# A change to a kernel

A Trainium2 kernel in Tile. Each change is traced through the code before it is run; then its result is given, and at the end why.

## The inputs

The reference program's inputs, by name, type and shape:

~~~text
L0_attn_x: float32 [2, 1024, 512]
L0_attn_Wq: float32 [512, 512]
L0_attn_bq: float32 [512]
L0_attn_Wk: float32 [128, 512]
L0_attn_bk: float32 [128]
L0_attn_Wv: float32 [128, 512]
L0_attn_bv: float32 [128]
L0_attn_Wo: float32 [512, 512]
L0_attn_bo: float32 [512]
L0_ffn_gate_w: float32 [1408, 512]
L0_ffn_up_w: float32 [1408, 512]
L0_ffn_down_w: float32 [512, 1408]
L0_ffn_gate_s: float32 [1408]
L0_ffn_up_s: float32 [1408]
L0_ffn_down_s: float32 [512]
~~~

## The kernel

This version passes the check below.

~~~python
import math
import concourse.bass as bass
import concourse.tile as tile
from concourse import mybir
from concourse.masks import make_identity
F32 = mybir.dt.float32
AF = mybir.ActivationFunctionType
ALU = mybir.AluOpType
AX = mybir.AxisListType
PSUM = bass.MemoryType.PSUM
P = 128
B, T, D = 2, 1024, 512
HQ, HKV, HD = 32, 8, 16
G = HQ // HKV
E = 32
INTER = 1408
NT = T // P
NC = D // P
NF = INTER // P
W = D + 2 * HKV * HD
QK = D + HKV * HD
KV = D + HKV * HD
HALF = 512
NH = T // HALF
TH = HALF // P
SCALE = 1.0 / math.sqrt(HD)
EPS = 1e-5
TB = 512
NB = B * T // TB
TBT = TB // P
def attn_ffn_kernel(tc, x, wqkv, bqkv, wo, bo, rope, wg, wu, wd, gs, us, ds, out):
    nc = tc.nc
    def pool(name, bufs=1, **kw):
        return tc.alloc_tile_pool(name=name, bufs=bufs, **kw)
    base = pool("base")
    ident = base.tile([P, P], F32, name="ident")
    make_identity(nc, ident)
    epst = base.tile([P, 1], F32, name="epst")
    nc.vector.memset(epst, EPS)
    xr = []
    for b in range(B):
        xr_b = base.tile([P, NT, D], F32, name=f"xr{b}")
        xr.append(xr_b)
    dsb = base.tile([P, D], F32, name="dsb")
    gst = base.tile([P, NF], F32, name="gst")
    ust = base.tile([P, NF], F32, name="ust")
    ap1 = pool("ap1")
    ap2 = pool("ap2", 2)
    ap3 = pool("ap3", 3)
    qp1 = pool("qp1", side="right")
    qp2 = pool("qp2", 2, side="right")
    ps_a = pool("ps_a", 2, space=PSUM)
    ps_b = pool("ps_b", 2, space=PSUM)
    ps_v = pool("ps_v", 1, space=PSUM)
    ps_t = pool("ps_t", 1, space=PSUM)
    def load_x(b, t0, t1):
        nc.sync.dma_start(
            out=xr[b][:, t0:t1, :],
            in_=x[b, t0 * P : t1 * P, :].rearrange("(t p) d -> p t d", p=P),
        )
    wqkv_sb = qp1.tile([P, NC, W], F32, name="wqkv_sb")
    bqkv_sb = qp1.tile([P, W], F32, name="bqkv_sb")
    rope_sb = qp1.tile([P, NT, 2, HD], F32, name="rope_sb")
    rows = qp1.tile([P, NT, W], F32, name="rows")
    wo_sb = ap1.tile([P, NC, D], F32, name="wo_sb")
    bo_sb = ap1.tile([P, D], F32, name="bo_sb")
    load_x(0, 0, 1)
    for c in range(NC):
        nc.sync.dma_start(out=wqkv_sb[:, c, :], in_=wqkv[:, c, :])
    nc.sync.dma_start(out=bqkv_sb, in_=bqkv.to_broadcast([P, W]))
    nc.sync.dma_start(out=rope_sb, in_=rope)
    load_x(0, 1, 4)
    load_x(0, 4, 8)
    load_x(1, 0, 4)
    load_x(1, 4, 8)
    nc.sync.dma_start(out=wo_sb, in_=wo)
    nc.sync.dma_start(out=bo_sb, in_=bo.to_broadcast([P, D]))
    nc.sync.dma_start(out=dsb, in_=ds.to_broadcast([P, D]))
    nc.sync.dma_start(out=gst, in_=gs)
    nc.sync.dma_start(out=ust, in_=us)
    ka = ap1.tile([P, NT, G, E], F32, name="ka")
    nc.gpsimd.memset(ka, 1.0)
    qas, vas = [], []
    for i in range(2):
        qa = ap1.tile([P, NT, G, E], F32, name=f"qa{i}")
        nc.gpsimd.memset(qa, 0.0)
        qas.append(qa)
    for i in range(3):
        va = ap1.tile([P, NT, E], F32, name=f"va{i}")
        nc.gpsimd.memset(va, 1.0)
        vas.append(va)
    def transposed(src, dst):
        pt = ps_t.tile([P, 4, P], F32, tag="pt", name="pt")
        for c in range(4):
            nc.tensor.transpose(pt[:, c, :], src(c), ident)
        nc.scalar.copy(dst, pt)
    def qkv(b, t):
        xT = qp2.tile([P, NC, P], F32, tag="xT", name="xT")
        transposed(lambda c: xr[b][:, t, c * P : (c + 1) * P], xT)
        pq = ps_b.tile([P, 2, HALF], F32, tag="pb", name="pq")
        pq = pq.rearrange("p a n -> p (a n)")
        for n0, n1 in ((0, D), (D, W)):
            for c in range(NC):
                nc.tensor.matmul(
                    pq[:, n0:n1], xT[:, c, :], wqkv_sb[:, c, n0:n1], start=c == 0, stop=c == NC - 1
                )
        raw = qp2.tile([P, W], F32, tag="raw", name="raw")
        nc.vector.tensor_tensor(raw, pq[:, 0:W], bqkv_sb, ALU.add)
        nh = HQ + HKV
        heads = raw[:, 0:QK].rearrange("p (h d) -> p h d", d=HD)
        r1 = qp2.tile([P, nh, HD], F32, tag="r1", name="r1")
        r2 = qp2.tile([P, nh, HD], F32, tag="r2", name="r2")
        h2 = HD // 2
        nc.gpsimd.tensor_tensor(
            r1, heads, rope_sb[:, t, 0:1, :].to_broadcast([P, nh, HD]), ALU.mult
        )
        for to, fr in ((0, h2), (h2, 0)):
            nc.gpsimd.tensor_tensor(
                r2[:, :, to : to + h2],
                heads[:, :, fr : fr + h2],
                rope_sb[:, t, 1:2, to : to + h2].to_broadcast([P, nh, h2]),
                ALU.mult,
            )
        nc.vector.tensor_tensor(
            rows[:, t, 0:QK], r1.rearrange("p h d -> p (h d)"), r2.rearrange("p h d -> p (h d)"), ALU.add
        )
        nc.gpsimd.tensor_copy(rows[:, t, KV:W], raw[:, KV:W])
    units = [(b, g) for b in range(B) for g in range(HKV)]
    KT, QT, QBT, MX = {}, {}, {}, {}
    def prep_copies(u):
        g = units[u][1]
        nc.gpsimd.tensor_copy(
            ka[:, :, :, 0:HD],
            rows[:, :, D + g * HD : D + (g + 1) * HD].unsqueeze(2).to_broadcast([P, NT, G, HD]),
        )
        nc.gpsimd.tensor_copy(
            qas[u % 2][:, :, :, 0:HD],
            rows[:, :, g * G * HD : (g + 1) * G * HD].rearrange("p t (j d) -> p t j d", d=HD),
        )
        nc.gpsimd.tensor_copy(vas[u % 3][:, :, 0:HD], rows[:, :, KV + g * HD : KV + (g + 1) * HD])
        KT[u] = ap3.tile([P, T], F32, tag="KT", name=f"KT{u}")
        QT[u] = ap2.tile([P, T], F32, tag="QT", name=f"QT{u}")
    def turned(rows_of, to, half):
        transposed(
            lambda c: rows_of[:, half * TH + c, :, :].rearrange("p j e -> p (j e)"),
            to[:, half * HALF : (half + 1) * HALF].rearrange("p (c n) -> p c n", n=P),
        )
    def prep_turn(u, half):
        turned(ka, KT[u], half)
        turned(qas[u % 2], QT[u], half)
    def max_step(u, t, half, heads):
        if u not in MX:
            MX[u] = ap2.tile([P, NT, G, NH], F32, tag="mx", name=f"mx{u}")
        for j in heads:
            pa = ps_a.tile([P, HALF], F32, tag="pa", name="pa")
            nc.tensor.matmul(
                pa,
                QT[u][j * E : j * E + HD, t * P : (t + 1) * P],
                KT[u][j * E : j * E + HD, half * HALF : (half + 1) * HALF],
                start=True,
                stop=True,
            )
            nc.vector.tensor_reduce(MX[u][:, t, j, half : half + 1], pa, AX.X, ALU.max)
    def max_done(u, half):
        if half == 0:
            QBT[u] = ap2.tile([P, T], F32, tag="QBT", name=f"QBT{u}")
        ts = slice(half * TH, (half + 1) * TH)
        nc.vector.tensor_reduce(
            qas[u % 2][:, ts, :, HD], MX[u][:, ts, :, :], AX.X, ALU.max, negate=True
        )
        turned(qas[u % 2], QBT[u], half)
    def exp_step(u, qh, kc, pair, prob):
        pb = ps_b.tile([P, 2, HALF], F32, tag="pb", name="pb")
        for i in range(2):
            r = slice((2 * pair + i) * E, (2 * pair + i) * E + HD + 1)
            nc.tensor.matmul(
                pb[:, i, :],
                KT[u][r, kc * P : (kc + 1) * P],
                QBT[u][r, qh * HALF : (qh + 1) * HALF],
                start=True,
                stop=True,
            )
        nc.scalar.activation(prob[:, 2 * pair : 2 * pair + 2, :], pb, AF.Exp, scale=SCALE)
    def av_step(u, pv, kc, prob):
        for j in range(G):
            nc.tensor.matmul(
                pv[j * E : (j + 1) * E, :],
                vas[u % 3][:, kc, :],
                prob[:, j, :],
                start=kc == 0,
                stop=kc == NT - 1,
            )
    ATT = {}
    def normalise(u, qh, pv):
        b, g = units[u]
        if b not in ATT:
            ATT[b] = ap1.tile([P, NT, D], F32, tag="att", name=f"att{b}")
        o = ap2.tile([P, HALF], F32, tag="o", name="o")
        nc.vector.tensor_copy(o, pv)
        pt = ps_t.tile([P, TH, P], F32, tag="pt", name="pt")
        for c in range(TH):
            nc.tensor.transpose(pt[:, c, :], o[:, c * P : (c + 1) * P], ident)
        pt = pt.rearrange("p c (j e) -> p c j e", e=E)
        rec = ap2.tile([P, TH, G], F32, tag="rec", name="rec")
        nc.vector.reciprocal(rec, pt[:, :, :, HD])
        nc.vector.tensor_tensor(
            ATT[b][:, qh * TH : (qh + 1) * TH, g * G * HD : (g + 1) * G * HD].rearrange(
                "p c (j d) -> p c j d", d=HD
            ),
            pt[:, :, :, 0:HD],
            rec.unsqueeze(3).to_broadcast([P, TH, G, HD]),
            ALU.mult,
        )
    def stats(mv_t, row, p):
        st = p.tile([P, 6], F32, tag="st", name="st")
        nc.vector.bn_stats(st, row)
        nc.vector.bn_aggr(mv_t, st)
    def rstd(mv, p, n):
        sd = p.tile([P, n], F32, tag="sd", name="sd")
        nc.scalar.activation(sd, mv[:, :, 1], AF.Sqrt, bias=epst)
        rs = p.tile([P, n], F32, tag="rs", name="rs")
        nc.vector.reciprocal(rs, sd)
        return rs
    MV = {}
    def residual_bias(b):
        nc.gpsimd.tensor_tensor(
            xr[b], xr[b], bo_sb.unsqueeze(1).to_broadcast([P, NT, D]), ALU.add
        )
    def project(b, t):
        if b not in MV:
            MV[b] = ap2.tile([P, NT, 2], F32, tag="mv", name=f"mv{b}")
        attT = ap2.tile([P, NC, P], F32, tag="attT", name="attT")
        transposed(lambda c: ATT[b][:, t, c * P : (c + 1) * P], attT)
        py = ps_a.tile([P, D], F32, tag="pa", name="py")
        for c in range(NC):
            nc.tensor.matmul(py, attT[:, c, :], wo_sb[:, c, :], start=c == 0, stop=c == NC - 1)
        nc.vector.tensor_tensor(xr[b][:, t, :], py, xr[b][:, t, :], ALU.add)
        stats(MV[b][:, t, :], xr[b][:, t, :], ap2)
    def norm1(b):
        rs = rstd(MV[b], ap2, NT)
        for t in range(NT):
            nc.vector.tensor_scalar(
                xr[b][:, t, :],
                xr[b][:, t, :],
                MV[b][:, t, 0:1],
                rs[:, t : t + 1],
                ALU.subtract,
                ALU.mult,
            )
    def max_part(u, s):
        return [lambda hs=hs: max_step(u, s // NH, s % NH, hs) for hs in ((0, 1), (2, 3))]
    n_units = len(units)
    n_steps = NH * NT
    for t in range(NT):
        qkv(0, t)
    residual_bias(0)
    for u in (0, 1):
        prep_copies(u)
        for half in range(NH):
            prep_turn(u, half)
        if u == 0:
            for s in range(n_steps):
                for f in max_part(0, s):
                    f()
            max_done(0, 0)
    fp = wg_sb = wu_sb = None
    for u in range(n_units):
        b, g = units[u]
        for s in range(n_steps):
            qh, kc = divmod(s, NT)
            if kc == 0:
                pv = ps_v.tile([P, HALF], F32, tag="pv", name="pv")
                late = None
            beside = max_part(u + 1, s) if u + 1 < n_units else [lambda: None] * 2
            prob = ap2.tile([P, G, HALF], F32, tag="prob", name="prob")
            for pair in range(2):
                exp_step(u, qh, kc, pair, prob)
                beside[pair]()
            if late is not None:
                av_step(u, pv, *late)
            late = (kc, prob)
            if kc == NT - 1:
                av_step(u, pv, *late)
                normalise(u, qh, pv)
            if s == 1:
                max_done(u, 1)
            if s == NT and u + 1 < n_units:
                max_done(u + 1, 0)
            if g == HKV - 2 and b + 1 < B and 1 < s <= NT + 1:
                qkv(b + 1, s - 2)
                if s == NT + 1:
                    residual_bias(b + 1)
            if u + 2 < n_units:
                if s == NT + 2:
                    prep_copies(u + 2)
                if s in (NT + 3, NT + 5):
                    prep_turn(u + 2, (s - NT - 3) // 2)
            if g == 0 and b > 0 and s < NT - 1:
                project(b - 1, s)
                if s == NT - 2:
                    project(b - 1, NT - 1)
                    norm1(b - 1)
        if u == n_units - 3:
            qp2.release()
            qp1.release()
            fp = pool("fp", side="right")
            wg_sb = fp.tile([P, NC, INTER], F32, name="wg_sb")
            wu_sb = fp.tile([P, NC, INTER], F32, name="wu_sb")
            for c in range(NC):
                nc.sync.dma_start(out=wg_sb[:, c, :], in_=wg[:, c, :])
                nc.sync.dma_start(out=wu_sb[:, c, :], in_=wu[:, c, :])
    for t in range(NT):
        project(B - 1, t)
    norm1(B - 1)
    for p in (ps_t, ps_v, ps_b, ps_a, ap3, ap2, ap1):
        p.release()
    fp1 = pool("fp1")
    fp2 = pool("fp2", 2)
    ps_g = pool("ps_g", 2, space=PSUM)
    ps_u = pool("ps_u", 2, space=PSUM)
    ps_d = pool("ps_d", 2, space=PSUM)
    ps_x = pool("ps_x", 2, space=PSUM)
    wd_sb = fp1.tile([P, NF, D], F32, name="wd_sb")
    nc.sync.dma_start(out=wd_sb, in_=wd)
    def tokens(n, t):
        i = n * TBT + t
        return xr[i // NT][:, i % NT, :]
    def ffn_in(n):
        x1T = fp2.tile([P, NC, TB], F32, tag="x1T", name="x1T")
        for t in range(TBT):
            px = ps_x.tile([P, NC, P], F32, tag="px", name="px")
            for c in range(NC):
                nc.tensor.transpose(px[:, c, :], tokens(n, t)[:, c * P : (c + 1) * P], ident)
            nc.vector.tensor_copy(x1T[:, :, t * P : (t + 1) * P], px)
        return x1T
    def ffn_hidden(x1T, h, f):
        pg = ps_g.tile([P, TB], F32, tag="pg", name="pg")
        pu = ps_u.tile([P, TB], F32, tag="pu", name="pu")
        for w, p in ((wg_sb, pg), (wu_sb, pu)):
            for c in range(NC):
                nc.tensor.matmul(
                    p, w[:, c, f * P : (f + 1) * P], x1T[:, c, :], start=c == 0, stop=c == NC - 1
                )
        sg = fp2.tile([P, TB], F32, tag="sg", name="sg")
        nc.scalar.activation(sg, pg, AF.Sigmoid, scale=gst[:, f : f + 1])
        gg = fp2.tile([P, TB], F32, tag="gg", name="gg")
        nc.vector.scalar_tensor_tensor(gg, pg, gst[:, f : f + 1], sg, ALU.mult, ALU.mult)
        nc.vector.scalar_tensor_tensor(h[:, f, :], pu, ust[:, f : f + 1], gg, ALU.mult, ALU.mult)
    def ffn_out(n, h):
        mv = fp2.tile([P, TBT, 2], F32, tag="mv2", name="mv2")
        for t in range(TBT):
            pd = ps_d.tile([P, D], F32, tag="pd", name="pd")
            for f in range(NF):
                nc.tensor.matmul(
                    pd, h[:, f, t * P : (t + 1) * P], wd_sb[:, f, :], start=f == 0, stop=f == NF - 1
                )
            y = fp2.tile([P, D], F32, tag="y", name="y")
            nc.vector.tensor_tensor(y, pd, dsb, ALU.mult)
            nc.vector.tensor_tensor(tokens(n, t), y, tokens(n, t), ALU.add)
            stats(mv[:, t, :], tokens(n, t), fp2)
        rs = rstd(mv, fp2, TBT)
        for t in range(TBT):
            yo = fp2.tile([P, D], F32, tag="yo", name="yo")
            nc.vector.tensor_scalar(
                yo, tokens(n, t), mv[:, t, 0:1], rs[:, t : t + 1], ALU.subtract, ALU.mult
            )
            i = n * TBT + t
            nc.sync.dma_start(out=out[i // NT, (i % NT) * P : (i % NT + 1) * P, :], in_=yo)
    before = None
    x1T = ffn_in(0)
    for n in range(NB):
        h = fp2.tile([P, NF, TB], F32, tag="h", name="h")
        for f in range(NF):
            ffn_hidden(x1T, h, f)
            if f == 1 and before is not None:
                ffn_out(*before)
        before = (n, h)
        if n + 1 < NB:
            x1T = ffn_in(n + 1)
    ffn_out(*before)
    for p in (ps_x, ps_d, ps_u, ps_g, fp2, fp1, fp, base):
        p.release()
def _laid_out(i):
    import numpy as np
    def chunks(w):
        wt = np.asarray(w).T
        return np.ascontiguousarray(wt.reshape(-1, P, wt.shape[1]).transpose(1, 0, 2))
    qkv = [np.asarray(i[f"L0_attn_{k}"]) for k in ("Wq", "Wk", "Wv")]
    bias = [np.asarray(i[f"L0_attn_{k}"]) for k in ("bq", "bk", "bv")]
    inv = (1.0 / np.float32(10000.0) ** (np.arange(0, HD, 2, dtype=np.float32) / np.float32(HD))).astype(
        np.float32
    )
    ang = np.arange(T, dtype=np.float32)[:, None] * inv[None, :]
    cos, sin = np.cos(ang), np.sin(ang)
    rope = np.stack([np.concatenate([cos, cos], 1), np.concatenate([-sin, sin], 1)], 1)
    rope = rope.astype(np.float32).reshape(NT, P, 2, HD).transpose(1, 0, 2, 3)
    return {
        "x": np.asarray(i["L0_attn_x"]),
        "wqkv": chunks(np.concatenate(qkv, 0)),
        "bqkv": np.concatenate(bias)[None, :],
        "wo": chunks(i["L0_attn_Wo"]),
        "bo": np.asarray(i["L0_attn_bo"])[None, :],
        "rope": rope,
        "wg": chunks(i["L0_ffn_gate_w"]),
        "wu": chunks(i["L0_ffn_up_w"]),
        "wd": chunks(i["L0_ffn_down_w"]),
        "gs": np.asarray(i["L0_ffn_gate_s"]).reshape(NF, P).T,
        "us": np.asarray(i["L0_ffn_up_s"]).reshape(NF, P).T,
        "ds": np.asarray(i["L0_ffn_down_s"])[None, :],
    }
def kernel(**inputs):
    import numpy as np
    import concourse.bacc as bacc
    from concourse.bass_utils import run_bass_kernel_spmd
    nc = bacc.Bacc("TRN2", target_bir_lowering=False, num_devices=1)
    arrays, args = {}, []
    for name, a in _laid_out(inputs).items():
        a = np.ascontiguousarray(a)
        arrays[f"in_{name}_dram"] = a
        args.append(
            nc.dram_tensor(f"in_{name}_dram", a.shape, mybir.dt.from_np(a.dtype), kind="ExternalInput").ap()
        )
    args.append(nc.dram_tensor("out_0_dram", (B, T, D), F32, kind="ExternalOutput").ap())
    with tile.TileContext(nc) as tc:
        attn_ffn_kernel(tc, *args)
    r = run_bass_kernel_spmd(nc, [arrays], core_ids=[0])
    return r.results[0]["out_0_dram"]
~~~

## The check

Each version is built for the chip and then run in the instruction-level simulator with its race detector on. The run must end, and the outputs must be finite and agree with the reference within bounds. A version can fail by a data race, a semaphore race, a deadlock, NaN or inf, wrong values, a read of memory that it has not written, or a refusal by the build. The simulator fills memory that was never written with NaN and refuses most reads of bytes that still belong to an earlier tile. Tile gives a tile its slot at its first write; tiles of one tag take their slots in the order in which the code first writes them, while other ready work may be reordered; a deadlock over slots is found when the kernel is built.

## Change 1, to the kernel above

~~~diff
--- before.py
+++ after.py
@@ -49,8 +49,8 @@
     ap3 = pool("ap3", 3)
     qp1 = pool("qp1", side="right")
     qp2 = pool("qp2", 2, side="right")
-    ps_a = pool("ps_a", 2, space=PSUM)
-    ps_b = pool("ps_b", 2, space=PSUM)
+    ps_a = pool("ps_a", 3, space=PSUM)
+    ps_b = pool("ps_b", 3, space=PSUM)
     ps_v = pool("ps_v", 1, space=PSUM)
     ps_t = pool("ps_t", 1, space=PSUM)
     def load_x(b, t0, t1):
@@ -61,7 +61,7 @@
     wqkv_sb = qp1.tile([P, NC, W], F32, name="wqkv_sb")
     bqkv_sb = qp1.tile([P, W], F32, name="bqkv_sb")
     rope_sb = qp1.tile([P, NT, 2, HD], F32, name="rope_sb")
-    rows = qp1.tile([P, NT, W], F32, name="rows")
+    rows = [qp1.tile([P, NT, W], F32, name=f"rows{b}") for b in range(B)]
     wo_sb = ap1.tile([P, NC, D], F32, name="wo_sb")
     bo_sb = ap1.tile([P, D], F32, name="bo_sb")
     load_x(0, 0, 1)
@@ -94,22 +94,28 @@
         for c in range(4):
             nc.tensor.transpose(pt[:, c, :], src(c), ident)
         nc.scalar.copy(dst, pt)
+    XT, AT = {}, {}
+    def qkv_turn(b, t):
+        XT[b, t] = qp2.tile([P, NC, P], F32, tag="xT", name="xT")
+        transposed(lambda c: xr[b][:, t, c * P : (c + 1) * P], XT[b, t])
     def qkv(b, t):
-        xT = qp2.tile([P, NC, P], F32, tag="xT", name="xT")
-        transposed(lambda c: xr[b][:, t, c * P : (c + 1) * P], xT)
-        pq = ps_b.tile([P, 2, HALF], F32, tag="pb", name="pq")
-        pq = pq.rearrange("p a n -> p (a n)")
+        xT = XT.pop((b, t))
+        raw = qp2.tile([P, W], F32, tag="raw", name="raw")
         for n0, n1 in ((0, D), (D, W)):
+            pq = ps_a.tile([P, HALF], F32, tag="pa", name="pq")
             for c in range(NC):
                 nc.tensor.matmul(
-                    pq[:, n0:n1], xT[:, c, :], wqkv_sb[:, c, n0:n1], start=c == 0, stop=c == NC - 1
+                    pq[:, 0 : n1 - n0],
+                    xT[:, c, :],
+                    wqkv_sb[:, c, n0:n1],
+                    start=c == 0,
+                    stop=c == NC - 1,
                 )
-        raw = qp2.tile([P, W], F32, tag="raw", name="raw")
-        nc.vector.tensor_tensor(raw, pq[:, 0:W], bqkv_sb, ALU.add)
+            nc.vector.tensor_tensor(raw[:, n0:n1], pq[:, 0 : n1 - n0], bqkv_sb[:, n0:n1], ALU.add)
         nh = HQ + HKV
         heads = raw[:, 0:QK].rearrange("p (h d) -> p h d", d=HD)
-        r1 = qp2.tile([P, nh, HD], F32, tag="r1", name="r1")
-        r2 = qp2.tile([P, nh, HD], F32, tag="r2", name="r2")
+        r1 = qp1.tile([P, nh, HD], F32, tag="r1", name="r1")
+        r2 = qp1.tile([P, nh, HD], F32, tag="r2", name="r2")
         h2 = HD // 2
         nc.gpsimd.tensor_tensor(
             r1, heads, rope_sb[:, t, 0:1, :].to_broadcast([P, nh, HD]), ALU.mult
@@ -121,23 +127,28 @@
                 rope_sb[:, t, 1:2, to : to + h2].to_broadcast([P, nh, h2]),
                 ALU.mult,
             )
-        nc.vector.tensor_tensor(
-            rows[:, t, 0:QK], r1.rearrange("p h d -> p (h d)"), r2.rearrange("p h d -> p (h d)"), ALU.add
-        )
-        nc.gpsimd.tensor_copy(rows[:, t, KV:W], raw[:, KV:W])
+        nc.gpsimd.tensor_tensor(
+            rows[b][:, t, 0:QK],
+            r1.rearrange("p h d -> p (h d)"),
+            r2.rearrange("p h d -> p (h d)"),
+            ALU.add,
+        )
+        nc.gpsimd.tensor_copy(rows[b][:, t, KV:W], raw[:, KV:W])
     units = [(b, g) for b in range(B) for g in range(HKV)]
     KT, QT, QBT, MX = {}, {}, {}, {}
     def prep_copies(u):
-        g = units[u][1]
+        b, g = units[u]
         nc.gpsimd.tensor_copy(
             ka[:, :, :, 0:HD],
-            rows[:, :, D + g * HD : D + (g + 1) * HD].unsqueeze(2).to_broadcast([P, NT, G, HD]),
+            rows[b][:, :, D + g * HD : D + (g + 1) * HD].unsqueeze(2).to_broadcast([P, NT, G, HD]),
         )
         nc.gpsimd.tensor_copy(
             qas[u % 2][:, :, :, 0:HD],
-            rows[:, :, g * G * HD : (g + 1) * G * HD].rearrange("p t (j d) -> p t j d", d=HD),
-        )
-        nc.gpsimd.tensor_copy(vas[u % 3][:, :, 0:HD], rows[:, :, KV + g * HD : KV + (g + 1) * HD])
+            rows[b][:, :, g * G * HD : (g + 1) * G * HD].rearrange("p t (j d) -> p t j d", d=HD),
+        )
+        nc.gpsimd.tensor_copy(
+            vas[u % 3][:, :, 0:HD], rows[b][:, :, KV + g * HD : KV + (g + 1) * HD]
+        )
         KT[u] = ap3.tile([P, T], F32, tag="KT", name=f"KT{u}")
         QT[u] = ap2.tile([P, T], F32, tag="QT", name=f"QT{u}")
     def turned(rows_of, to, half):
@@ -145,12 +156,11 @@
             lambda c: rows_of[:, half * TH + c, :, :].rearrange("p j e -> p (j e)"),
             to[:, half * HALF : (half + 1) * HALF].rearrange("p (c n) -> p c n", n=P),
         )
-    def prep_turn(u, half):
-        turned(ka, KT[u], half)
-        turned(qas[u % 2], QT[u], half)
-    def max_step(u, t, half, heads):
+    def max_pair(u, s, heads):
+        t, half = divmod(s, NH)
         if u not in MX:
             MX[u] = ap2.tile([P, NT, G, NH], F32, tag="mx", name=f"mx{u}")
+        made = []
         for j in heads:
             pa = ps_a.tile([P, HALF], F32, tag="pa", name="pa")
             nc.tensor.matmul(
@@ -160,43 +170,55 @@
                 start=True,
                 stop=True,
             )
+            made.append((j, pa))
+        for j, pa in made:
             nc.vector.tensor_reduce(MX[u][:, t, j, half : half + 1], pa, AX.X, ALU.max)
-    def max_done(u, half):
+    def max_rows(u, half):
         if half == 0:
             QBT[u] = ap2.tile([P, T], F32, tag="QBT", name=f"QBT{u}")
         ts = slice(half * TH, (half + 1) * TH)
         nc.vector.tensor_reduce(
             qas[u % 2][:, ts, :, HD], MX[u][:, ts, :, :], AX.X, ALU.max, negate=True
         )
-        turned(qas[u % 2], QBT[u], half)
-    def exp_step(u, qh, kc, pair, prob):
-        pb = ps_b.tile([P, 2, HALF], F32, tag="pb", name="pb")
-        for i in range(2):
-            r = slice((2 * pair + i) * E, (2 * pair + i) * E + HD + 1)
+    def exp_pair(u, s, heads, prob):
+        qh, kc = divmod(s, NT)
+        made = []
+        for j in heads:
+            pb = ps_b.tile([P, HALF], F32, tag="pb", name="pb")
+            r = slice(j * E, j * E + HD + 1)
             nc.tensor.matmul(
-                pb[:, i, :],
+                pb,
                 KT[u][r, kc * P : (kc + 1) * P],
                 QBT[u][r, qh * HALF : (qh + 1) * HALF],
                 start=True,
                 stop=True,
             )
-        nc.scalar.activation(prob[:, 2 * pair : 2 * pair + 2, :], pb, AF.Exp, scale=SCALE)
-    def av_step(u, pv, kc, prob):
+            made.append((j, pb))
+        for j, pb in made:
+            nc.scalar.activation(prob[:, j, :], pb, AF.Exp, scale=SCALE)
+    PV = {}
+    def av(u, s, prob):
+        qh, kc = divmod(s, NT)
+        if kc == 0:
+            PV[u, qh] = ps_v.tile([P, HALF], F32, tag="pv", name="pv")
         for j in range(G):
             nc.tensor.matmul(
-                pv[j * E : (j + 1) * E, :],
+                PV[u, qh][j * E : (j + 1) * E, :],
                 vas[u % 3][:, kc, :],
                 prob[:, j, :],
                 start=kc == 0,
                 stop=kc == NT - 1,
             )
+        if kc == NT - 1:
+            o = ap2.tile([P, HALF], F32, tag="o", name="o")
+            nc.vector.tensor_copy(o, PV.pop((u, qh)))
+            PV["o"] = (u, qh, o)
     ATT = {}
-    def normalise(u, qh, pv):
+    def normalise():
+        u, qh, o = PV.pop("o")
         b, g = units[u]
         if b not in ATT:
             ATT[b] = ap1.tile([P, NT, D], F32, tag="att", name=f"att{b}")
-        o = ap2.tile([P, HALF], F32, tag="o", name="o")
-        nc.vector.tensor_copy(o, pv)
         pt = ps_t.tile([P, TH, P], F32, tag="pt", name="pt")
         for c in range(TH):
             nc.tensor.transpose(pt[:, c, :], o[:, c * P : (c + 1) * P], ident)
@@ -226,11 +248,13 @@
         nc.gpsimd.tensor_tensor(
             xr[b], xr[b], bo_sb.unsqueeze(1).to_broadcast([P, NT, D]), ALU.add
         )
+    def project_turn(b, t):
+        AT[b, t] = ap2.tile([P, NC, P], F32, tag="attT", name="attT")
+        transposed(lambda c: ATT[b][:, t, c * P : (c + 1) * P], AT[b, t])
     def project(b, t):
         if b not in MV:
             MV[b] = ap2.tile([P, NT, 2], F32, tag="mv", name=f"mv{b}")
-        attT = ap2.tile([P, NC, P], F32, tag="attT", name="attT")
-        transposed(lambda c: ATT[b][:, t, c * P : (c + 1) * P], attT)
+        attT = AT.pop((b, t))
         py = ps_a.tile([P, D], F32, tag="pa", name="py")
         for c in range(NC):
             nc.tensor.matmul(py, attT[:, c, :], wo_sb[:, c, :], start=c == 0, stop=c == NC - 1)
@@ -247,59 +271,75 @@
                 ALU.subtract,
                 ALU.mult,
             )
-    def max_part(u, s):
-        return [lambda hs=hs: max_step(u, s // NH, s % NH, hs) for hs in ((0, 1), (2, 3))]
     n_units = len(units)
     n_steps = NH * NT
+    beside = {}
+    def at(u, s, *calls):
+        n = u * n_steps + s
+        beside.setdefault(n, []).extend(calls)
+    for u in range(n_units):
+        if u:
+            at(u, 0, lambda u=u: max_rows(u, 1))
+            at(u, 1, normalise)
+            at(u, 2, lambda u=u: turned(qas[u % 2], QBT[u], 1))
+        at(u, 9, normalise)
+        if u + 1 < n_units:
+            at(u, NT, lambda u=u: max_rows(u + 1, 0))
+            at(u, NT + 2, lambda u=u: turned(qas[(u + 1) % 2], QBT[u + 1], 0))
+        if u + 2 < n_units:
+            at(u, NT + 2, lambda u=u: prep_copies(u + 2))
+            for half in range(NH):
+                at(u, NT + 4 + 2 * half, lambda u=u, half=half: turned(ka, KT[u + 2], half))
+                at(
+                    u,
+                    NT + 5 + 2 * half,
+                    lambda u=u, half=half: turned(qas[u % 2], QT[u + 2], half),
+                )
+    for b in range(1, B):
+        for t in range(NT):
+            u, s = (b - 1) * HKV + 2 + t // 2, (3, 6)[t % 2]
+            at(u, s, lambda b=b, t=t: qkv_turn(b, t))
+            at(u, s + 1, lambda b=b, t=t: qkv(b, t))
+        at((b - 1) * HKV + 6, 3, lambda b=b: residual_bias(b))
+        for t in range(NT):
+            u, s = b * HKV + t // 4, (3, 4, 5, 6)[t % 4]
+            at(u, s, lambda b=b, t=t: project_turn(b - 1, t))
+            at(u, s + 1, lambda b=b, t=t: project(b - 1, t))
+        at(b * HKV + 1, 8, lambda b=b: norm1(b - 1))
+    order = tc.manual_schedule()
+    order.__enter__()
+    qkv_turn(0, 0)
     for t in range(NT):
+        if t + 1 < NT:
+            qkv_turn(0, t + 1)
         qkv(0, t)
     residual_bias(0)
     for u in (0, 1):
         prep_copies(u)
         for half in range(NH):
-            prep_turn(u, half)
+            turned(ka, KT[u], half)
+            turned(qas[u], QT[u], half)
         if u == 0:
             for s in range(n_steps):
-                for f in max_part(0, s):
-                    f()
-            max_done(0, 0)
+                for heads in ((0, 1), (2, 3)):
+                    max_pair(0, s, heads)
+            for half in range(NH):
+                max_rows(0, half)
+                turned(qas[0], QBT[0], half)
     fp = wg_sb = wu_sb = None
+    late = None
     for u in range(n_units):
-        b, g = units[u]
         for s in range(n_steps):
-            qh, kc = divmod(s, NT)
-            if kc == 0:
-                pv = ps_v.tile([P, HALF], F32, tag="pv", name="pv")
-                late = None
-            beside = max_part(u + 1, s) if u + 1 < n_units else [lambda: None] * 2
             prob = ap2.tile([P, G, HALF], F32, tag="prob", name="prob")
-            for pair in range(2):
-                exp_step(u, qh, kc, pair, prob)
-                beside[pair]()
+            for i in range(2):
+                exp_pair(u, s, (2 * i, 2 * i + 1), prob)
+                if u + 1 < n_units:
+                    max_pair(u + 1, s, (2 - 2 * i, 3 - 2 * i))
             if late is not None:
-                av_step(u, pv, *late)
-            late = (kc, prob)
-            if kc == NT - 1:
-                av_step(u, pv, *late)
-                normalise(u, qh, pv)
-            if s == 1:
-                max_done(u, 1)
-            if s == NT and u + 1 < n_units:
-                max_done(u + 1, 0)
-            if g == HKV - 2 and b + 1 < B and 1 < s <= NT + 1:
-                qkv(b + 1, s - 2)
-                if s == NT + 1:
-                    residual_bias(b + 1)
-            if u + 2 < n_units:
-                if s == NT + 2:
-                    prep_copies(u + 2)
-                if s in (NT + 3, NT + 5):
-                    prep_turn(u + 2, (s - NT - 3) // 2)
-            if g == 0 and b > 0 and s < NT - 1:
-                project(b - 1, s)
-                if s == NT - 2:
-                    project(b - 1, NT - 1)
-                    norm1(b - 1)
+                av(*late)
+            late = (u, s, prob)
+            for f in beside.get(u * n_steps + s, ()):
+                f()
         if u == n_units - 3:
             qp2.release()
             qp1.release()
@@ -309,9 +349,15 @@
             for c in range(NC):
                 nc.sync.dma_start(out=wg_sb[:, c, :], in_=wg[:, c, :])
                 nc.sync.dma_start(out=wu_sb[:, c, :], in_=wu[:, c, :])
+    av(*late)
+    normalise()
+    project_turn(B - 1, 0)
     for t in range(NT):
+        if t + 1 < NT:
+            project_turn(B - 1, t + 1)
         project(B - 1, t)
     norm1(B - 1)
+    order.__exit__(None, None, None)
     for p in (ps_t, ps_v, ps_b, ps_a, ap3, ap2, ap1):
         p.release()
     fp1 = pool("fp1")
~~~

### Trace

1. The hunks, in order.
- `ps_a` and `ps_b` go from 2 to 3 buffers, and tag `pb` shrinks from `[P, 2, HALF]` to `[P, HALF]`.
- `rows` becomes one tile per batch in `qp1`.
- `qkv` splits into `qkv_turn` and `qkv`. It now takes `pa` tiles, r1/r2 move to `qp1`, and the rows add moves to GpSimd.
- `prep_copies` indexes `rows[b]`; `prep_turn` goes.
- `max_pair`, `max_rows`, `exp_pair` and `av` replace the step functions. `normalise` takes `o` from `PV["o"]`.
- `project_turn` splits off `project`, with `attT` passed through `AT`.
- A table `beside` places calls at (u, s), and everything runs under `tc.manual_schedule()`.
- The tail drains `late`, `normalise` and the last projections.

2. PSUM banks. `pa` is 512 fp32, one 2 KiB bank, times 3; `pb` is one bank, times 3; `pv` and `pt` take one each. 3+3+1+1 = 8, exactly the eight banks the Trainium skill's PSUM page gives. The old sum was 2+4+1+1 = 8. The widest `pq` part is `pq[:, 0:512]`, so each matmul stays in one bank.

3. SBUF bytes per partition, rounding tiles to 32.
- base: 512+32+2×16384+2048+64+64 = 35488.
- ap1: wo 8192, bo 2048, ka 4096, qa 8192, va 3072, att 16384 = 41984.
- ap2: QT 4096, mx 256, QBT 4096, prob 8192, o 2048, rec 64, mv 64, attT 2048, st/sd/rs 96 = 20960, doubled 41920.
- ap3: 12288.
- qp1: wqkv 12288, bqkv 3072, rope 1024, rows 2×24576 = 49152, r1/r2 5120 = 70656.
- qp2: (2048+3072)×2 = 10240.
The total is 212576. The Trainium skill's SBUF page gives about 208 KiB usable. It fits by a few hundred bytes on this count; the margin is thin, but the printed numbers do not exceed it.

4. New operand legality. The GpSimd add reads `r1`, `r2` and writes `rows[b]`, all SBUF. The DVE add into `raw[:, n0:n1]` has one PSUM input, `pq`. `exp_pair` gives ACT one PSUM bank at a time. Nothing puts PSUM on GpSimd. Closed.

5. Are xT and rows written before they are read? `qkv_turn(0, 0)` precedes the loop; trip t=0 makes XT[0,1] and then consumes XT[0,0]; trip 7 makes none. Two xT slots suffice. For b=1, t=0 lands at u=2, s=3 and 4; t=7 at u=5, s=6 and 7. `residual_bias(1)` comes at u=6, s=3, after the last turn of raw x. `prep_copies(8)`, the first reader of `rows[1]`, is at u=6, s=10. The last reader is `prep_copies(15)` at u=13, s=10, before `qp1.release()` at the end of u=13.

6. Does the maximum column reach `QBT` in time? `max_pair(u+1, s)` uses `t, half = divmod(s, 2)`, so rows 0–3 finish at s=7; `max_rows(u+1, 0)` runs at s=8 and its turn at s=10. `max_rows(u, 1)` runs at (u, 0) and its turn at (u, 2); `exp_pair` needs half 1 from s=8. `prep_copies(u+2)` overwrites `qas[u % 2]` at s=10, after that turn. KT[u+2] is turned at s=12 and 14, QT[u+2] at 13 and 15, before `max_pair(u+2, 0)` at (u+1, 0). Every first read follows its write.

7. Rotation of the others. `av` for s runs in step s+1, so two `prob` slots suffice. `vas[(u+2) % 3]` last served u-1, whose final `av` is at (u, 0), before (u, 10). KT[u+2] takes the slot of KT[u-1], already finished. In `av` the copy `nc.vector.tensor_copy(o, PV.pop((u, qh)))` is written before the next half's first `pv` matmul, so one `pv` slot works. `PV["o"]` is set at steps 8 and next 0 and popped at 9 and next 1. For `pa`, both reductions of a pair are written before any later tile needs their slots.

8. Tag `att`: one slot, `ap1 = pool("ap1")` with bufs=1, and `ATT[b] = ap1.tile([P, NT, D], F32, tag="att", ...)` remains. Does ATT[0] see its last reader before ATT[1] sees its first write? ATT[1] is made when `normalise` first handles b=1, which is unit 8, qh=0. `av` for (8, 7) runs in step 8 and `at(u, 9, normalise)` follows, so the first write of att1 is the DVE multiply at (8, 9).

9. The readers of ATT[0] are `project_turn(0, t)` calls, placed by `u, s = b * HKV + t // 4, (3, 4, 5, 6)[t % 4]` with b=1. Trips t=0..3 give u=8, s=3..6. Trip t=4 gives u = 8 + 1 = 9, s=3; trip t=7 gives u=9, s=6. Four transposing reads of ATT[0] therefore come after (8, 9) in the written order. The old code ran `project(b - 1, s)` at s=0..6 of g == 0, with t=7 also at s=6. All reads preceded the first `normalise` of unit 8 at s=7.

10. Can the later reads go ahead of the write? The att1 multiply waits until att0 is released, and the release depends on all of att0's accessors, the PE transposes at (9, 3) to (9, 6) among them. The code is under `manual_schedule`, so order stays as written. The DVE multiply blocks its in-order queue; at (8, 10) `max_pair` needs DVE reductions to free its three `pa` banks. PE fills those and stalls, far short of (9, 3). Independently, the transposes at (9, 3) need the single `pt` bank, which `normalise` holds until that very multiply has read it. The cycle closes: multiply waits for transposes, transposes wait for multiply.

11. The tail. The ATT[1] reads after the loop follow the final `normalise`, and `norm1(0)` at (9, 8) follows `project(0, 7)` at (9, 7). Neither alters step 10.

12. Weighing. Steps 2 to 7 close; space is tight but fits as counted. The `att` slot is a certain cycle on the written order, and slot cycles are met when the kernel is built, before any value is computed. The forecast is a deadlock over the one `att` buffer, with the thin space margin as the only rival outcome.

Verdict before the run: it deadlocks (chance of passing: 4 in 100).

### Result

The version deadlocked.

~~~text
DeadlockException: Deadlock detected!
Tile att1_5441 (needed by I-5449, InstTensorTensor from kernel.py::228) is waiting for a slot of tag 'att' of pool 'ap1' (bufs=1); all of that tag's slots are held by att0_910.
Tile pa_5471 (needed by I-5472, InstMatmult from kernel.py::166) is waiting for a slot of tag 'pa' (without tag= or offset=, a tile's tag is its name) of pool 'ps_a' (bufs=3); all of that tag's slots are held by pa_5457, pa_5459, pa_5469.
If the tiles on a line above must be live at the same time, raise bufs= for their tag or give some of them another tag.
  line 470, in kernel: with tile.TileContext(nc) as tc:
~~~

## Trying a fix

Steps 9 and 10 found this. I-5449, the first write of att1_5441, waits at (8, 9) for att0_910, whose last four turns sit at (9, 3) to (9, 6). Tile pa_5471 waits behind the stalled reductions. The repair is to place all eight turns before (8, 9).

~~~diff
--- before.py
+++ after.py
@@ -303,5 +303,5 @@
         at((b - 1) * HKV + 6, 3, lambda b=b: residual_bias(b))
         for t in range(NT):
-            u, s = b * HKV + t // 4, (3, 4, 5, 6)[t % 4]
+            u, s = b * HKV, t + 1
             at(u, s, lambda b=b, t=t: project_turn(b - 1, t))
             at(u, s + 1, lambda b=b, t=t: project(b - 1, t))
~~~

Turns now run at (8, 1) to (8, 8): the first follows unit 7's normalise, entered earlier in the same step, and the last precedes the write at (8, 9). Each project precedes the next turn, so two attT slots suffice, and no space is added. The shared pt bank is freed by each copy before its next use. A second fault hidden behind the deadlock, in a race or in pool space, is the remaining risk, and it looks small. Chance of passing: 88 in 100.

The patched version passed the check.

The pass confirms that eight turns at (8, 1) to (8, 8) let att0_910 go before the write at (8, 9), and that no second fault was hidden; the patched version was not run on a chip. The patch cures the fault with one `att` slot. It gives up the spread of the projections over units 8 and 9: all eight turns now stand beside unit 8.

## Why change 1 failed

A tile's slot is given at the next tile's first write, and only once every access to the old tile is over. Tag `att` has one slot, and four turns that read `ATT[0]` were written after the first write to `ATT[1]`. PE can run past the blocked DVE multiply, as the slots held by `pa_5457`, `pa_5459` and `pa_5469` show. It then stops at `pa_5471`, because the reductions that would free a `pa` slot are queued behind the multiply, and so it never reaches those turns. The old loop had all the reads first, by placing its last `project(b - 1, NT - 1)` ahead of unit 8's first `normalise`.

On a chip. The build stops while the instructions are being ordered, so no program exists and nothing reaches a chip.

The trace in hindsight. The forecast of a deadlock was right, and steps 8, 9 and 10 decided it. One summary line is too wide: step 1 says that everything runs under `tc.manual_schedule()`, but that block opens after the first loads and memsets and closes before the feed-forward part. The rival outcome, the thin margin of step 3, is settled as fitting: the patched version changes no pool or tile, and it built and ran. The second cycle in step 10, over the `pt` bank, is not named by the message; the first `pt` request written behind the blocked multiply is already `turned(qas[(u + 1) % 2], QBT[u + 1], 0)` at (8, 10).

To carry over. When a change spreads a tile's reads over later steps under a fixed order, compute the step of its last read and the step of the first write to the next tile of that tag. With one slot, a read written after that write closes a cycle when it, or anything it has to wait for, stands behind that write in an engine's order or waits for its result. Writing every read before that write avoids the cycle.
